# A change to a kernel

A Trainium2 kernel in raw Bass. Each change is traced through the code before it is run; then its result is given, and at the end why.

## The inputs

From the reference program:

~~~python
kernel_name = 'mk_seq_postln_d4_jaxref_r8_f6d7b0'
~~~

The reference program's inputs, by name, type and shape:

~~~text
L0_attn_X: float32 [8, 512, 128]
L0_attn_W_in: float32 [128, 384]
L0_attn_b_in: float32 [384]
L0_attn_W_out: float32 [128, 128]
L0_attn_b_out: float32 [128]
L0_attn_gamma: float32 [128]
L0_attn_beta: float32 [128]
L0_ffn_gate_w: float32 [8, 128]
L0_ffn_expert_bias: float32 [8]
L0_ffn_w1: float32 [8, 128, 352]
L0_ffn_w2: float32 [8, 352, 128]
L0_ffn_w3: float32 [8, 128, 352]
L1_attn_W_attn: float32 [128, 384]
L1_attn_b_attn: float32 [384]
L1_attn_W_proj: float32 [128, 128]
L1_attn_b_proj: float32 [128]
L1_attn_temperature: float32 [1]
L1_ffn_w1_w: float32 [512, 128]
L1_ffn_w1_s: float32 [512]
L1_ffn_w2_w: float32 [512, 128]
L1_ffn_w2_s: float32 [512]
L1_ffn_h1_w: float32 [512, 512]
L1_ffn_h1_s: float32 [512]
L1_ffn_h2_w: float32 [512, 512]
L1_ffn_h2_s: float32 [512]
L1_ffn_w3_w: float32 [128, 512]
L1_ffn_w3_s: float32 [128]
L2_attn_wq: float32 [128, 128]
L2_attn_wk: float32 [128, 128]
L2_attn_wv: float32 [128, 128]
L2_ffn_router: float32 [128, 8]
L2_ffn_experts_gate: float32 [8, 128, 64]
L2_ffn_experts_up: float32 [8, 128, 64]
L2_ffn_experts_down: float32 [8, 64, 128]
L2_ffn_shared_gate: float32 [128, 128]
L2_ffn_shared_up: float32 [128, 128]
L2_ffn_shared_down: float32 [128, 128]
L3_attn_Wqkv: float32 [128, 384]
L3_attn_Wo: float32 [128, 128]
L3_attn_bo: float32 [128]
L3_ffn_router_w: float32 [8, 128]
L3_ffn_w1: float32 [8, 512, 128]
L3_ffn_b1: float32 [8, 512]
L3_ffn_w2: float32 [8, 128, 512]
L3_ffn_b2: float32 [8, 128]
~~~

## The kernel

This version passes the check below. Parts that the changes do not touch are left out, as marked.

~~~python
import concourse.bass as bass
from concourse import mybir
from contextlib import ExitStack, contextmanager
FP32 = mybir.dt.float32
F32R = mybir.dt.float32r
ACT = mybir.ActivationFunctionType
ALU = mybir.AluOpType
AX = mybir.AxisListType
B, S, D = 8, 512, 128
P = 128
NT = S // P
H, DH = 16, 8
HG = 4
NG = H // HG
NGRP = B * NG
R = 32
EPS = 1e-5
SHIFT = 3 * DH
def within(index, count):
    return not isinstance(index, int) or 0 <= index < count
@contextmanager
def cleared(nc, semaphores):
    yield
    with nc.Block() as block:
        @block.sync
        def _(sp):
# ... lines 27 to 35 left out
    nc.vector.tensor_scalar(var_eps[:, :], mean_var[:, :, 1], EPS, None, ALU.add).then_inc(ready, 1)
def attention_phase(nc, name, x_sb, dram, const, rope, causal, alibi, pre_norm, residual, prefetch):
    ctx, used = ExitStack(), []
    with ctx:
        def sb(label, shape, dt=FP32):
            return ctx.enter_context(nc.sbuf_tensor(f"{name}_{label}", shape, dt))
        def sem(label):
            used.append(ctx.enter_context(nc.semaphore(f"{name}_{label}")))
# ... lines 44 to 50 stand in the diff
        exp_scale = 1.0 if alibi else DH ** -0.5
        w_qkv = sb("w_qkv", [P, 3 * D])
        w_out = sb("w_out", [P, D])
        b_out = sb("b_out", [P, D])
        b_qkv = sb("b_qkv", [P, 3 * D]) if has_bias else None
        tables = sb("tables", [P, 2, NT, D]) if rope else None
        q_scale = sb("q_scale", [P, 1]) if alibi else None
        gamma = sb("gamma", [P, 2]) if pre_norm else None
        x_in = sb("x_in", [P, NT, D])
# ... lines 60 to 66 left out
        bias_cols = sb("bias_cols", [P, NG * NT * HG * 2]) if alibi else None
        v_stage = sb("v_stage", [P, 2, NT, D])
        v_heads = sb("v_heads", [P, NT, H, R])
        q_cat = [sb(f"q_cat{i}", [P, NT, HG, R]) for i in range(NCAT)]
        k_cat = [sb(f"k_cat{i}", [P, NT, HG, R]) for i in range(NCAT)]
        k_maskT = [sb(f"k_maskT{i}", [P, HG, S], F32R) for i in range(NG)]
        qT = [sb(f"qT{i}", [P, S], F32R) for i in range(2)]
        q_shiftT = [sb(f"q_shiftT{i}", [P, S], F32R) for i in range(2)]
        probs = [sb(f"probs{i}", [P, HG, PL]) for i in range(2)]
        neg_max = [sb(f"neg_max{i}", [P, NT, HG]) for i in range(2)]
        outT = sb("outT", [P, S])
        r_sum = sb("r_sum", [P, NT, HG])
        heads = sb("heads", [P, NT, D])
        headsT = sb("headsT", [P, S])
        y = sb("y", [P, NT, D])
        stats = sb("stats", [P, NT, 6])
        stats0 = y[:, :, :].rearrange("p t c -> p (t c)")[:, 0:6 * B * NT].rearrange("p (t k) -> p t k", k=6)
        mean_var = sb("mean_var", [P, NT, 2])
        var_eps = sb("var_eps", [P, NT])
        rstd = sb("rstd", [P, NT])
# ... lines 87 to 96 stand in the diff
        columns_set = sem("columns_set")
        x_in_ready = sem("x_in_ready")
        xT_psum, xT_ready = sem("xT_psum"), sem("xT_ready")
        qkv_psum, qkv_ready = sem("qkv_psum"), sem("qkv_ready")
        q_rotated, k_rotated = sem("q_rotated"), sem("k_rotated")
        passed = sem("passed")
        cats_ready = sem("cats_ready")
        v_ready = sem("v_ready")
        kT_psum, kT_ready = sem("kT_psum"), sem("kT_ready")
        qT_psum, qT_ready = sem("qT_psum"), sem("qT_ready")
        s1_psum, max_done = sem("s1_psum"), sem("max_done")
        shift_ready = sem("shift_ready")
        qs_psum, qs_ready = sem("qs_psum"), sem("qs_ready")
        st_psum, exp_done = sem("st_psum"), sem("exp_done")
        acc_psum, outT_ready = sem("acc_psum"), sem("outT_ready")
        out_psum, heads_ready = sem("out_psum"), sem("heads_ready")
        hT_psum, hT_ready = sem("hT_psum"), sem("hT_ready")
        y_psum, y_ready = sem("y_psum"), sem("y_ready")
        var_ready, rstd_ready = sem("var_ready"), sem("rstd_ready")
        ctx.enter_context(cleared(nc, used))
# ... lines 117 to 125 stand in the diff
            at = UNITS * g + q - LAG
            return at // UNITS, at % UNITS // NT, at % NT
        @block.sync
        def _(sp):
            tiles = {"w_qkv": w_qkv, "w_out": w_out, "b_out": b_out, "b_qkv": b_qkv,
                     "gamma": gamma, "q_scale": q_scale, "bias_cols": bias_cols}
            for key in dram["loads"]:
                sp.dma_start(tiles[key][:, :], dram[key]).then_inc(loaded, 16)
# ... lines 134 to 139 left out
        def run(engine, body):
            body(0)
            body(1)
            with engine.Fori(2, B) as b:
                body(b)
            body(B)
            body(B + 1)
# ... lines 147 to 176 stand in the diff
                            if q == 0:
                                pe.wait_ge(kT_ready, G + 1)
                                pe.wait_ge(qT_ready, G + 1)
                            if later(n, 2):
                                pe.wait_ge(max_done, n - 1)
                            k_len = P * (t + 1) if causal else S
                            m = nc.tensor.matmul(s1[t % 2][:, 0:k_len], qT[g % 2][:, t * P:(t + 1) * P],
                                                 k_maskT[g][:, j, 0:k_len], start=True, stop=not causal)
                            if causal:
                                m = nc.tensor.matmul(s1[t % 2][:, t * P:k_len], ident_r[:, :], mask_qk[:, :],
                                                     start=False, stop=True)
# ... lines 188 to 203 stand in the diff
                                m = nc.tensor.matmul(bank[:, 0:P], ident_r[:, :], mask_kq[:, :], start=False, stop=True)
                            m.then_inc(st_psum, 1)
                        if q in V_AT and within(G - 2, NGRP):
# ... lines 207 to 216 stand in the diff
                                m = nc.tensor.matmul(
                                    acc[R * j:R * j + R, S - lens[kt]:S], v_heads[:, kt, (g - 2) % NG * HG + j, :],
                                    probs[g % 2][:, j, offs[kt]:offs[kt] + lens[kt]],
                                    start=(kt == 0), stop=(kt == NT - 1), tile_position=(0, R * j))
                            if kt == NT - 1:
# ... lines 222 to 253 stand in the diff
            act.wait_ge(loaded, ALL_LOADED)
            def body(b):
                g0 = (b - 1) * NG
# ... lines 257 to 263 stand in the diff
                            nc.scalar.activation(q_shiftT[(g - 1) % 2][:, :], misc[:, :], ACT.Copy).then_inc(qs_ready, 1)
                        hg, j, kt = second_pass(g, q)
                        GU = g0 + hg
                        if within(GU, NGRP):
                            n = GU * UNITS + NT * j + kt
                            act.wait_ge(st_psum, n + 1)
# ... lines 270 to 298 stand in the diff
                            if pre_norm:
                                nc.scalar.activation(xT[:, :], misc[:, :], ACT.Identity, bias=gamma[:, 1:2],
# ... lines 301 to 307 stand in the diff
                            nc.scalar.activation(headsT[:, :], misc[:, :], ACT.Copy).then_inc(hT_ready, 1)
            run(act, body)
        @block.gpsimd
        def _(pool):
            pool.wait_ge(loaded, ALL_LOADED)
            if pre_norm:
                pool.wait_ge(stats0_ready, 1)
# ... lines 315 to 323 left out
            def stack(b, g):
                G = b * NG + g
                q, k = (qk_rot[:, n, :, g * HG * DH:(g + 1) * HG * DH].rearrange("p t (j d) -> p t j d", j=HG)
                        for n in range(2))
                qc, kc = q_cat[g % NCAT], k_cat[g % NCAT]
# ... lines 329 to 331 left out
                if later(G, NCAT):
                    pool_wait(qs_psum, G - NCAT + 1)
# ... lines 334 to 340 left out
            def rotate_keys(b):
                pool_wait(qkv_ready, (b + 1) * NT)
# ... lines 343 to 348 left out
            def place_v(b, slot):
                if later(b, 1):
                    pool_wait(acc_psum, b * NG)
# ... lines 352 to 370 left out
        def _(dve):
            V = nc.vector
            for c in q_cat + k_cat:
                V.memset(c[:, :, :, :], 0.0)
            dve.drain()
            for c in q_cat:
                V.memset(c[:, :, :, SHIFT + 2:SHIFT + 4], 1.0)
            for c in k_cat:
# ... lines 379 to 381 left out
            if alibi:
                cols = bias_cols[:, :].rearrange("p (g t j r) -> p g t j r", g=NG, t=NT, j=HG)
                for g in range(NG):
                    V.tensor_copy(k_cat[g][:, :, :, SHIFT + 2:SHIFT + 4], cols[:, g])
                    V.tensor_scalar(q_cat[g][:, :, :, SHIFT + 4:SHIFT + 6], cols[:, g], -1.0, None, ALU.mult)
# ... lines 387 to 400 left out
            def rows_in(b):
                if later(b, 1):
                    dve.wait_ge(xT_psum, b)
                if not pre_norm:
                    V.tensor_copy(x_in[:, :, :], x_sb[:, bass.ts(b, NT), :]).then_inc(x_in_ready, 1)
                    return
                for t in range(NT):
                    tt = b * NT + t
                    m = V.tensor_scalar(x_in[:, t, :], x_sb[:, tt, :], norm0[:, tt, 0:1], rstd0[:, tt, :],
                                        ALU.subtract, ALU.mult)
                m.then_inc(x_in_ready, 1)
            def take_qkv(b, t):
                dve.wait_ge(qkv_psum, b * NT + t + 1)
                if t == 0 and later(b, 1):
                    dve.wait_ge(k_rotated, b)
                if t == 0 and later(b, 2):
                    dve.wait_ge(v_ready, b - 1)
                v_dst = v_stage[:, b % 2, t, :]
                if has_bias:
                    V.tensor_tensor(qk[:, t, :, :], misc[:, 0:2 * D], b_qkv[:, 0:2 * D], ALU.add)
                    V.tensor_tensor(v_dst, misc[:, 2 * D:3 * D], b_qkv[:, 2 * D:3 * D], ALU.add).then_inc(qkv_ready, 1)
                else:
                    V.tensor_copy(qk[:, t, :, :], misc[:, 0:2 * D])
                    V.tensor_copy(v_dst, misc[:, 2 * D:3 * D]).then_inc(qkv_ready, 1)
            def rotate_queries(b, piece):
                if piece == 0:
                    if later(b, 1):
                        dve.wait_ge(cats_ready, b * NG)
                    dve.wait_ge(qkv_ready, (b + 1) * NT)
                    if rope:
                        V.tensor_tensor(qk_rot[:, 0, :, :], qk[:, :, 0, :], tables[:, 0, :, :], ALU.mult)
                    else:
                        V.tensor_scalar(qk_rot[:, 0, :, :], qk[:, :, 0, :], q_scale[:, 0:1], None,
                                        ALU.mult).then_inc(q_rotated, 1)
                elif rope and piece < 3:
                    o = piece - 1
                    V.tensor_tensor(q_tmp[:, :, o::2], qk[:, :, 0, 1 - o::2], tables[:, 1, :, o::2], ALU.mult)
                elif rope:
                    dve.drain()
                    V.tensor_tensor(qk_rot[:, 0, :, :], qk_rot[:, 0, :, :], q_tmp[:, :, :], ALU.add).then_inc(q_rotated, 1)
                elif piece == 1:
                    V.tensor_copy(qk_rot[:, 1, :, :], qk[:, :, 1, :]).then_inc(k_rotated, 1)
            def heads_out(b, g, G):
# ... lines 444 to 450 stand in the diff
                V.tensor_tensor(
                    heads[:, :, hg * HG * DH:(hg + 1) * HG * DH].rearrange("p t (j d) -> p t j d", j=HG),
                    slots[:, :, :, 0:DH], r_sum[:, :, :].unsqueeze(3).to_broadcast([P, NT, HG, DH]),
                    ALU.mult).then_inc(heads_ready, 1)
            def add_and_norm(a, step):
                if step == 0:
                    dve.wait_ge(y_psum, a + 1)
                    V.scalar_tensor_tensor(y[:, :, :], x_sb[:, bass.ts(a, NT), :], residual, misc_t, ALU.mult,
                                           ALU.add).then_inc(y_ready, 1)
                if step == 1:
                    dve.drain()
                    V.tensor_tensor(y[:, :, :], y[:, :, :], b_out[:, :].unsqueeze(1).to_broadcast([P, NT, D]), ALU.add)
                if step in (2, 3):
                    if step == 2:
                        dve.drain()
                    for t in (2 * step - 4, 2 * step - 3):
                        V.bn_stats(stats[:, t, :], y[:, t, :])
                if step == 4:
                    dve.drain()
                    for t in range(NT):
                        V.bn_aggr(mean_var[:, t, :], stats[:, t, :])
                if step == 5:
                    dve.drain()
                    V.tensor_scalar(var_eps[:, :], mean_var[:, :, 1], EPS, None, ALU.add).then_inc(var_ready, 1)
            def body(b):
                g0 = (b - 1) * NG
                for g in range(NG):
                    G = g0 + g
                    for q in range(UNITS):
                        if (g, q) == (0, 1) and within(b, B):
                            rows_in(b)
                        if within(G, NGRP):
                            j, t = q // NT, q % NT
                            V_in = s1[t % 2][:, 0:P * (t + 1) if causal else S]
                            dve.wait_ge(s1_psum, G * UNITS + q + 1)
                            V.tensor_reduce(neg_max[g % 2][:, t, j:j + 1], V_in, AX.X, ALU.max,
                                            negate=True).then_inc(max_done, 1)
                            if q == UNITS - 1:
                                dve.drain()
                                qc = q_cat[g % NCAT]
                                V.tensor_copy(qc[:, :, :, SHIFT].bitcast(F32R), neg_max[g % 2][:, :, :])
                                dve.drain()
                                V.tensor_tensor(qc[:, :, :, SHIFT + 1], neg_max[g % 2][:, :, :], qc[:, :, :, SHIFT],
                                                ALU.subtract).then_inc(shift_ready, 1)
                        if q == 2 and within(G - 3, NGRP):
# ... lines 496 to 507 stand in the diff
                                            rstd[:, t:t + 1], ALU.subtract, ALU.mult)
            run(dve, body)
            dve.drain()
E8, TOP = 8, 2
HID0 = 352
KT0 = [128, 128, 96]
HT3 = 4
# ... lines 515 to 559 left out
def experts_phase(nc, kind, x_sb, weights, const, I, loaded_now):
    ctx, used = ExitStack(), []
    with ctx:
        def sb(label, shape, dt=FP32):
            return ctx.enter_context(nc.sbuf_tensor(f"{kind}_{label}", shape, dt))
        def pb(label, shape=(P, S)):
            return ctx.enter_context(nc.psum_tensor(f"{kind}_{label}", list(shape), FP32))
        def sem(label):
            used.append(ctx.enter_context(nc.semaphore(f"{kind}_{label}")))
# ... lines 569 to 571 left out
        ident, neg_half = const["ident"], const["neg_half"]
        router, rank = sb("router", [P, E8]), sb("rank", [P, NT * E8])
        small = [(router, f"{kind}_router"), (rank, "rank_rows")]
        if m0:
# ... lines 576 to 582 left out
            UNITS, STEPS = E8 * len(KT0), E8
            x_scaled = [sb(f"x_scaled{i}", [P, NT, D]) for i in range(2)]
            xeT = [sb(f"xeT{i}", [P, S]) for i in range(2)]
            outT = sb("outT", [P, S])
            hid = [sb(f"hid{i}", [P, S]) for i in range(len(KT0))]
            xe_bank, accT = pb("xe_bank"), pb("accT")
        if m2:
# ... lines 590 to 592 left out
            UNITS = STEPS = E8 // 2 + 1
            hid = [sb(f"hid{i}", [P, S]) for i in range(UNITS)]
# ... lines 595 to 597 left out
        if m3:
# ... lines 599 to 602 left out
            UNITS, STEPS = E8 * HT3, E8 + 1
            hid = [[sb(f"hid{i}_{j}", [P, S]) for j in range(HT3)] for i in range(2)]
            hid_bank = [pb(f"hid_bank{i}") for i in range(4)]
            out_banks = [pb(f"out_bank{i}") for i in range(2)]
            acc = sb("acc", [P, NT, D])
# ... lines 608 to 610 left out
        misc = pb("misc")
        misc_t = misc[:, :].rearrange("p (t c) -> p t c", t=NT)
        logits = misc[:, 0:NT * E8].rearrange("p (t e) -> p t e", t=NT)
        x_in, xT_new, xT = sb("x_in", [P, NT, D]), sb("xT_new", [P, S]), sb("xT", [P, S])
# ... lines 615 to 623 left out
        x_in_ready, xT_psum, xT_new_ready = sem("x_in_ready"), sem("xT_psum"), sem("xT_new_ready")
# ... lines 625 to 631 left out
        acc_psum, outT_ready = sem("acc_psum"), sem("outT_ready")
# ... lines 633 to 636 left out
        ctx.enter_context(cleared(nc, used))
        block = ctx.enter_context(nc.Block())
# ... lines 639 to 642 left out
        def _(sp):
# ... lines 644 to 647 left out
        def some(index, count):
            return within(index, count)
        @block.tensor
        def _(pe):
            pe.wait_ge(loaded, ALL_LOADED)
            last = [None]
            def take_misc():
                if last[0] is not None:
                    pe.wait_ge(*last[0])
            def transposes(views_, full, done):
                take_misc()
                for t in range(NT):
                    m = nc.tensor.transpose(views_[t][0], views_[t][1], ident[:, :])
                m.then_inc(full, 1)
                last[0] = done
            def front(c, s):
                if s == 1 and some(c, B):
                    pe.wait_ge(x_in_ready, c + 1)
                    transposes([(misc_t[:, t, :], x_in[:, t, :]) for t in range(NT)], xT_psum, (xT_new_ready, c + 1))
                if s == 2 and some(c, B):
                    take_misc()
# ... lines 669 to 672 left out
                    last[0] = (logits_read, c + 1)
            def coefficients_down(m):
                pe.wait_ge(now_ready, m + 1)
                transposes([(misc[0:E8, t * P:(t + 1) * P], coef_now[:, t, :]) for t in range(NT)],
                           coefT_psum, (coefT_ready, m + 1))
            def products_m0(m, k, E):
                e, ht = k // 3, k % 3
                n = m * UNITS + k
# ... lines 681 to 684 left out
                for w, bank in ((w1, g_bank), (w3, u_bank)):
                    last_mm = nc.tensor.matmul(bank[k % 2][0:KT0[ht], :], w[:, e, ht * P:ht * P + KT0[ht]],
                                               xeT[e % 2][:, :], start=True, stop=True)
                last_mm.then_inc(hid_psum, 1)
            def second_m0(m, k):
                e, ht = k // 3, k % 3
                pe.wait_ge(hid_ready, m * UNITS + k + 1)
                if k == 0 and (not isinstance(m, int) or m >= 1):
                    pe.wait_ge(outT_ready, m)
                mm = nc.tensor.matmul(accT[:, :], w2[0:KT0[ht], e, ht, :], hid[ht][0:KT0[ht], :],
                                      start=(k == 0), stop=(k == UNITS - 1))
                mm.then_inc(hid_used, 1)
            def body_m0(c):
                m = c - 1
                if not isinstance(c, int):
                    last[0] = (logits_read, c)
                for s in range(STEPS):
                    E = m * E8 + s
                    for ht in range(3):
# ... lines 704 to 706 left out
                        if ht == 1 and some(E + 1, B * E8):
# ... lines 708 to 710 left out
                            for t in range(NT):
                                mm = nc.tensor.transpose(xe_bank[:, t * P:(t + 1) * P], x_scaled[(s + 1) % 2][:, t, :],
                                                         ident[:, :])
# ... lines 714 to 716 left out
                    if s == 1 and some(c - 2, B):
                        pe.wait_ge(outT_ready, c - 1)
                        transposes([(misc_t[:, t, :], outT[:, t * P:(t + 1) * P]) for t in range(NT)],
                                   y_psum, (y_read, c - 1))
                    front(c, s)
                if some(m, B):
                    second_m0(m, UNITS - 1)
            def body_m2(c):
                m = c - 1
                if not isinstance(c, int):
                    last[0] = (logits_read, c)
                def second(k):
                    pe.wait_ge(hid_ready, m * UNITS + k + 1)
                    if k == 0 and (not isinstance(m, int) or m >= 1):
                        pe.wait_ge(outT_ready, m)
                    mm = nc.tensor.matmul(out_bank[:, :], down[:, k, :], hid[k][:, :], start=(k == 0), stop=(k == UNITS - 1))
# ... lines 733 to 735 left out
                for s in range(STEPS):
                    n = m * UNITS + s
                    if some(m, B):
                        if not isinstance(n, int) or n >= 2:
                            pe.wait_ge(hid_ready, n if s == 0 else n - 1)
                        for w, bank in ((gate, g_bank), (up, u_bank)):
                            mm = nc.tensor.matmul(bank[s % 2][:, :], w[:, s, :], xT[:, :], start=True, stop=True)
# ... lines 743 to 753 left out
                    if s == 1 and some(c - 2, B):
                        pe.wait_ge(outT_ready, c - 1)
                        transposes([(misc_t[:, t, :], y_T[:, t * P:(t + 1) * P]) for t in range(NT)],
                                   y_psum, (y_read, c - 1))
                    front(c, s)
                if some(m, B):
                    second(UNITS - 1)
            def body_m3(c):
                m = c - 1
                if not isinstance(c, int):
                    last[0] = (logits_read, c)
                if some(m, B):
                    coefficients_down(m)
                for s in range(STEPS):
                    for i in range(HT3):
                        k = HT3 * s + i
                        if s < E8 and some(m, B):
                            n = m * UNITS + k
# ... lines 772 to 775 left out
                        if s >= 1 and some(m, B):
                            e, E = s - 1, m * E8 + s - 1
                            if i == 0:
                                pe.wait_ge(act_done, m * UNITS + HT3 * s)
                                if not isinstance(E, int) or E >= 2:
                                    pe.wait_ge(out_read, E - 1)
                            for kt in range(HT3):
                                mm = nc.tensor.matmul(out_banks[e % 2][:, i * D:(i + 1) * D],
                                                      hid[e % 2][kt][:, i * P:(i + 1) * P], w2[:, e, kt, :],
                                                      start=(kt == 0), stop=(kt == HT3 - 1))
                            if i == NT - 1:
                                mm.then_inc(hid_used, 1)
                    if s == 0 and some(m, B):
                        take_misc()
                        for t in range(NT):
                            mm = nc.tensor.matmul(misc_t[:, t, :], coefT[:, t * P:(t + 1) * P], b2[:, :],
                                                  start=True, stop=True)
                        mm.then_inc(base_psum, 1)
                        last[0] = (base_read, m + 1)
# ... lines 795 to 803 left out
        def _(act):
            act.wait_ge(loaded, ALL_LOADED)
            def front(c, s):
                if s == 1 and some(c, B):
                    act.wait_ge(xT_psum, c + 1)
                    if not m0 and (not isinstance(c, int) or c >= 1):
                        act.wait_ge(now_ready, c)
                    nc.scalar.activation(xT_new[:, :], misc[:, :], ACT.Copy).then_inc(xT_new_ready, 1)
                if s == 3 and some(c, B):
                    act.wait_ge(logits_read, c + 1)
                    nc.scalar.activation(prob[:, :, :], prob[:, :, :], ACT.Exp).then_inc(exp_ready, 1)
            def body(c):
                m = c - 1
                if not m0 and some(m, B):
                    act.wait_ge(coefT_psum, m + 1)
                    nc.scalar.activation(coefT[:, :], misc[0:E8, :], ACT.Copy).then_inc(coefT_ready, 1)
                for s in range(STEPS):
                    if m0:
                        E = m * E8 + s
                        for ht in range(3):
                            k = 3 * s + ht
                            n = m * UNITS + k
                            if k == 1 and some(c - 2, B):
                                act.wait_ge(acc_done, UNITS * (c - 1))
                                if not isinstance(c, int) or c - 2 >= 1:
                                    act.wait_ge(y_psum, c - 2)
                                nc.scalar.activation(outT[:, :], accT[:, :], ACT.Copy).then_inc(outT_ready, 1)
# ... lines 831 to 836 left out
                            if ht == 1 and some(E + 1, B * E8):
# ... lines 838 to 840 left out
                                nc.scalar.activation(xeT[(s + 1) % 2][:, :], xe_bank[:, :], ACT.Copy).then_inc(xeT_ready, 1)
                    if m2:
                        n = m * UNITS + s
                        if s == 0 and some(c - 2, B):
                            act.wait_ge(acc_done, UNITS * (c - 1))
                            if not isinstance(c, int) or c - 2 >= 1:
                                act.wait_ge(y_psum, c - 2)
                            nc.scalar.activation(y_T[:, :], out_bank[:, :], ACT.Copy).then_inc(outT_ready, 1)
# ... lines 849 to 853 left out
                        if s < E8 // 2 and some(m, B):
                            v = m * (E8 // 2) + s
                            act.wait_ge(c_psum, v + 1)
                            if not isinstance(v, int) or v >= 1:
                                act.wait_ge(hid_ready, m * UNITS + s)
                            nc.scalar.activation(c_rows[:, :], c_bank[:, :], ACT.Copy).then_inc(c_read, 1)
                    if m3 and s < E8:
                        for i in range(HT3):
                            k = HT3 * s + i
                            n = m * UNITS + k
# ... lines 864 to 879 left out
        def _(pool):
# ... lines 881 to 886 left out
        def _(dve):
# ... lines 888 to 890 left out
            def route(c):
# ... lines 892 to 905 left out
                for chosen in (best, second):
# ... lines 907 to 916 left out
                    if chosen is best:
# ... lines 918 to 944 left out
            def rows_in(c):
                if some(c, B):
                    if not isinstance(c, int) or c >= 1:
                        dve.wait_ge(xT_psum, c)
                    nc.vector.tensor_copy(x_in[:, :, :], x_sb[:, bass.ts(c, NT), :]).then_inc(x_in_ready, 1)
# ... lines 950 to 957 left out
            def tail(c, s):
                if s == 1 and some(c - 2, B):
                    x_rows = x_sb[:, bass.ts(c - 2, NT), :]
                    if not m3:
                        dve.wait_ge(y_psum, c - 1)
                        nc.vector.tensor_tensor(y[:, :, :], misc_t, x_rows, ALU.add).then_inc(y_read, 1)
# ... lines 964 to 971 left out
            def body(c):
                m = c - 1
                if not m0 and some(m, B):
                    dve.wait_ge(xT_new_ready, m + 1)
                    if not isinstance(m, int) or m >= 1:
                        dve.wait_ge(hid_psum, m * UNITS)
# ... lines 978 to 980 left out
                if m3:
                    if some(c - 2, B):
                        dve.drain()
                        nc.vector.tensor_copy(y[:, :, :], acc[:, :, :])
                        dve.drain()
                for s in range(STEPS):
                    if s == 0:
                        rows_in(c)
                    if m0:
                        E = m * E8 + s
                        for ht in range(3):
                            k = 3 * s + ht
                            n = m * UNITS + k
# ... lines 994 to 1001 left out
                    if m2 and some(m, B):
                        n = m * UNITS + s
# ... lines 1004 to 1015 left out
                    if m3 and some(m, B):
                        if s == 0:
                            dve.wait_ge(base_psum, m + 1)
                            nc.vector.tensor_tensor(acc[:, :, :], misc_t, x_sb[:, bass.ts(m, NT), :],
                                                    ALU.add).then_inc(base_read, 1)
                        else:
                            dve.drain()
                            dve.wait_ge(hid_used, m * E8 + s)
                            for t in range(NT):
                                mm = nc.vector.scalar_tensor_tensor(
                                    acc[:, t, :], out_banks[(s - 1) % 2][:, t * D:(t + 1) * D],
                                    coef[:, m * NT + t, s - 1:s], acc[:, t, :], ALU.mult, ALU.add)
# ... lines 1028 to 1036 left out
def ffn1_phase(nc, x_sb, weights, const, I, loaded_now):
    ctx, used = ExitStack(), []
    with ctx:
        def sb(label, shape, dt=FP32):
            return ctx.enter_context(nc.sbuf_tensor(f"f1_{label}", shape, dt))
        def sem(label):
            used.append(ctx.enter_context(nc.semaphore(f"f1_{label}")))
# ... lines 1044 to 1050 left out
        ident, neg_half = const["ident"], const["neg_half"]
        x_in, xT = sb("x_in", [P, NT, D]), sb("xT", [P, S])
# ... lines 1053 to 1057 left out
        banks = [ctx.enter_context(nc.psum_tensor(f"f1_bank{i}", [P, S], FP32)) for i in range(6)]
        misc = ctx.enter_context(nc.psum_tensor("f1_misc", [P, S], FP32))
        out_bank = ctx.enter_context(nc.psum_tensor("f1_out_bank", [P, S], FP32))
        out_t = out_bank[:, :].rearrange("p (t c) -> p t c", t=NT)
        loaded = sem("loaded")
        x_in_ready, xT_psum, xT_ready = sem("x_in_ready"), sem("xT_psum"), sem("xT_ready")
# ... lines 1064 to 1068 left out
        ctx.enter_context(cleared(nc, used))
        block = ctx.enter_context(nc.Block())
# ... lines 1071 to 1073 left out
        def _(sp):
# ... lines 1075 to 1077 left out
        def _(pe):
            pe.wait_ge(loaded, ALL_LOADED)
            def transpose_x(c):
                pe.wait_ge(x_in_ready, c + 1)
                for t in range(NT):
                    m = nc.tensor.transpose(misc[:, t * P:(t + 1) * P], x_in[:, t, :], ident[:, :])
                m.then_inc(xT_psum, 1)
            def first(c):
                pe.wait_ge(xT_ready, c + 1)
                for o in range(HT1):
# ... lines 1088 to 1090 left out
                    for w, bank in ((w1, 0), (w2, 1)):
                        m = nc.tensor.matmul(banks[2 * (o % 2) + bank][:, :], w[:, o * P:(o + 1) * P], xT[:, :],
# ... lines 1093 to 1130 left out
        def _(act):
            act.wait_ge(loaded, ALL_LOADED)
            def copy_xT(c):
                act.wait_ge(xT_psum, c + 1)
                if not isinstance(c, int) or c >= 1:
                    act.wait_ge(gu_psum, c * HT1)
                nc.scalar.activation(xT[:, :], misc[:, :], ACT.Copy).then_inc(xT_ready, 1)
# ... lines 1138 to 1166 left out
        def _(pool):
# ... lines 1168 to 1171 left out
        def _(dve):
            dve.wait_ge(loaded, ALL_LOADED)
            def rows_in(c):
                if not isinstance(c, int) or c >= 1:
                    dve.wait_ge(xT_psum, c)
                nc.vector.tensor_copy(x_in[:, :, :], x_sb[:, bass.ts(c, NT), :]).then_inc(x_in_ready, 1)
# ... lines 1178 to 1211 left out
def attention2_phase(nc, x_sb, const, I, prefetch):
    ctx, used = ExitStack(), []
    with ctx:
        def sb(label, shape, dt=FP32):
            return ctx.enter_context(nc.sbuf_tensor(f"a2_{label}", shape, dt))
        def pb(label):
            return ctx.enter_context(nc.psum_tensor(f"a2_{label}", [P, S], FP32))
        def sem(label):
            used.append(ctx.enter_context(nc.semaphore(f"a2_{label}")))
            return used[-1]
        ident, ident_r, mask_qk, neg_half = (const[k] for k in ("ident", "ident_r", "mask_qk", "neg_half"))
        SCALE = D ** -0.5
        w_qkv, tables = sb("w_qkv", [P, 3 * D]), sb("tables", [P, 2, NT, D])
        x_in, xT = sb("x_in", [P, NT, D]), sb("xT", [P, S])
        qk, qk_rot, qk_tmp = sb("qk", [P, NT, 2, D]), sb("qk_rot", [P, 2, NT, D]), sb("qk_tmp", [P, NT, D])
        v = sb("v", [P, 2, NT, D])
        qT, kT = sb("qT", [P, S]), sb("kT", [P, S])
# ... lines 1229 to 1235 left out
        misc, out_bank = pb("misc"), pb("out_bank")
        loaded, prefetched = sem("loaded"), sem("prefetched")
        x_in_ready, xT_psum, xT_ready = sem("x_in_ready"), sem("xT_psum"), sem("xT_ready")
        qkv_psum, qkv_ready, rotated = sem("qkv_psum"), sem("qkv_ready"), sem("rotated")
        qT_psum, qT_ready, kT_psum, kT_ready = sem("qT_psum"), sem("qT_ready"), sem("kT_psum"), sem("kT_ready")
# ... lines 1241 to 1244 left out
        ctx.enter_context(cleared(nc, used))
        block = ctx.enter_context(nc.Block())
        ALL_LOADED = 32
        @block.sync
        def _(sp):
# ... lines 1250 to 1263 left out
        def _(pe):
            pe.wait_ge(loaded, ALL_LOADED)
            def body(b):
                a = b - 1
                for s in range(6):
                    if s == 0 and within(b, B):
                        pe.wait_ge(x_in_ready, b + 1)
                        if not isinstance(b, int) or b >= 1:
                            pe.wait_ge(kT_ready, b)
                        for t in range(NT):
                            m = nc.tensor.transpose(misc[:, t * P:(t + 1) * P], x_in[:, t, :], ident[:, :])
                        m.then_inc(xT_psum, 1)
                    if s < NT and within(a, B):
                        n = a * NT + s
                        if s == 0:
                            pe.wait_ge(qT_ready, a + 1)
                            pe.wait_ge(kT_ready, a + 1)
# ... lines 1281 to 1286 left out
                    if s in (1, 2) and within(b, B):
                        for t in (2 * s - 2, 2 * s - 1):
                            n = b * NT + t
                            if t == 0:
                                pe.wait_ge(xT_ready, b + 1)
                            if not isinstance(n, int) or n >= 2:
                                pe.wait_ge(qkv_ready, n - 1)
# ... lines 1294 to 1314 left out
                    if s == 5 and within(b, B):
                        pe.wait_ge(rotated, b + 1)
                        for n, (full, done) in enumerate(((qT_psum, xT_ready), (kT_psum, qT_ready))):
                            pe.wait_ge(done, b + 1)
                            for t in range(NT):
                                m = nc.tensor.transpose(misc[:, t * P:(t + 1) * P], qk_rot[:, n, t, :], ident[:, :])
                            m.then_inc(full, 1)
            phase(pe, body)
        @block.scalar
        def _(act):
            act.wait_ge(loaded, ALL_LOADED)
            def body(b):
                a = b - 1
                for s in range(6):
                    if s == 0 and within(b, B):
                        act.wait_ge(xT_psum, b + 1)
                        if not isinstance(b, int) or b >= 1:
                            act.wait_ge(qkv_psum, b * NT)
                        nc.scalar.activation(xT[:, :], misc[:, :], ACT.Copy).then_inc(xT_ready, 1)
# ... lines 1334 to 1343 left out
                    if s in (1, 2) and within(b, B):
                        for t in (2 * s - 2, 2 * s - 1):
# ... lines 1346 to 1351 left out
                            nc.scalar.activation(v[:, b % 2, t, :], qkv_bank[t % 2][:, 2 * D:3 * D],
                                                 ACT.Copy).then_inc(qkv_ready, 1)
                    if 1 <= s <= NT and within(a, B):
# ... lines 1355 to 1358 left out
                        nc.scalar.activation(probsT[t % 2][:, 0:(t + 1) * P], pT_bank[t % 2][:, 0:(t + 1) * P],
                                             ACT.Copy).then_inc(pT_ready, 1)
                    if s == 5 and within(b, B):
                        for dst, full, done in ((qT, qT_psum, qT_ready), (kT, kT_psum, kT_ready)):
                            act.wait_ge(full, b + 1)
                            if not isinstance(b, int) or b >= 1:
                                act.wait_ge(s_psum, b * NT)
                            nc.scalar.activation(dst[:, :], misc[:, :], ACT.Copy).then_inc(done, 1)
            phase(act, body)
        @block.gpsimd
        def _(pool):
# ... lines 1370 to 1373 left out
        def _(dve):
            dve.wait_ge(loaded, ALL_LOADED)
            def body(b):
                a, V = b - 1, nc.vector
                for s in range(6):
                    if s == 0 and within(b, B):
                        if not isinstance(b, int) or b >= 1:
                            dve.wait_ge(xT_psum, b)
                        V.tensor_copy(x_in[:, :, :], x_sb[:, bass.ts(b, NT), :]).then_inc(x_in_ready, 1)
# ... lines 1383 to 1404 left out
                    if s == 3 and within(b, B):
                        dve.wait_ge(qkv_ready, (b + 1) * NT)
                        if not isinstance(b, int) or b >= 1:
                            dve.wait_ge(kT_psum, b)
# ... lines 1409 to 1471 left out
def program(nc, I, out, stages):
    ctx = ExitStack()
    with ctx:
        def sb(label, shape, dt=FP32):
            return ctx.enter_context(nc.sbuf_tensor(label, shape, dt))
# ... lines 1477 to 1484 left out
        loaded = ctx.enter_context(nc.semaphore("x_loaded"))
        converted = ctx.enter_context(nc.semaphore("consts_converted"))
        stored = ctx.enter_context(nc.semaphore("stored"))
        x_rows = I["x"].rearrange("(t p) c -> p t c", p=P)
        with nc.Block() as block:
            @block.sync
            def _(sp):
# ... lines 1492 to 1496 left out
            def _(dve):
# ... lines 1498 to 1503 left out
        def heads(name, loads, rope, alibi, **how):
# ... lines 1505 to 1530 left out
        with nc.Block() as block:
            @block.sync
            def _(sp):
# ... lines 1534 to 1548 left out
~~~

## The check

Each version is built for the chip and then run in the instruction-level simulator with its race detector on. The run must end, and the outputs must be finite and agree with the reference within bounds. A version can fail by a data race, a semaphore race, a deadlock, NaN or inf, wrong values, a read of memory that it has not written, or a refusal by the build. The simulator fills memory that was never written with NaN and refuses most reads of bytes that still belong to an earlier tile.

## Change 1, to the kernel above

~~~diff
--- before.py
+++ after.py
@@ -44,7 +44,6 @@
             return used[-1]
         has_bias = "b_qkv" in dram
         NCAT = NG
-        STR = NT
         lens = [S - P * kt if causal else S for kt in range(NT)]
         offs = [sum(lens[:kt]) for kt in range(NT)]
         PL = sum(lens)
@@ -87,10 +86,10 @@
         ident, head_mask, ident_r, mask_qk, mask_kq, neg_half = (
             const[k] for k in ("ident", "head_mask", "ident_r", "mask_qk", "mask_kq", "neg_half"))
         s1 = [ctx.enter_context(nc.psum_tensor(f"{name}_s1_{i}", [P, S], FP32)) for i in range(2)]
-        st = [ctx.enter_context(nc.psum_tensor(f"{name}_st_{i}", [P, S], FP32)) for i in range(STR)]
+        st = [ctx.enter_context(nc.psum_tensor(f"{name}_st_{i}", [P, S], FP32)) for i in range(3)]
         acc = ctx.enter_context(nc.psum_tensor(f"{name}_acc", [P, S], FP32))
-        misc = ctx.enter_context(nc.psum_tensor(f"{name}_misc", [P, S], FP32))
-        misc_t, acc_t = (m[:, :].rearrange("p (t c) -> p t c", t=NT) for m in (misc, acc))
+        turn, misc = (ctx.enter_context(nc.psum_tensor(f"{name}_{n}", [P, S], FP32)) for n in ("turn", "misc"))
+        turn_t, misc_t = (m[:, :].rearrange("p (t c) -> p t c", t=NT) for m in (turn, misc))
         loaded = sem("loaded")
         prefetched = sem("prefetched")
         stats0_ready, norm0_ready = sem("stats0_ready"), sem("norm0_ready")
@@ -117,9 +116,14 @@
         block = ctx.enter_context(nc.Block())
         ALL_LOADED = 16 * (len(dram["loads"]) + (1 if rope else 0))
         UNITS = HG * NT
-        LAG = UNITS + 4
-        V_AT = (9, 11, 12, 14)
-        QKV_AT = ((0, 12), (0, 14), (1, 9), (1, 11))
+        LAG = UNITS + 5
+        BODY = NG * UNITS
+        ST_BANK = [p % 3 for p in range(BODY - 1)] + [1]
+        K_AT = (4, 5, 7, 9)
+        V_AT = (8, 10, 12, 14)
+        QKV_AT = ((0, 9), (0, 11), (0, 13), (1, 7))
+        def bank_since(p):
+            return next(d for d in range(1, BODY) if ST_BANK[p - d] == ST_BANK[p])
         def later(index, first):
             return not isinstance(index, int) or index >= first
         def second_pass(g, q):
@@ -147,30 +151,29 @@
         @block.tensor
         def _(pe):
             pe.wait_ge(loaded, ALL_LOADED)
-            last = [None]
-            def take_misc():
-                if last[0] is not None:
-                    pe.wait_ge(*last[0])
-            def transposes(tiles, full, bank=misc_t):
+            last = {"turn": None, "misc": None}
+            def take(bank):
+                if last[bank] is not None:
+                    pe.wait_ge(*last[bank])
+            def transposes(bank, tiles, full, done):
+                take(bank)
                 for t in range(NT):
-                    m = nc.tensor.transpose(bank[:, t, :], tiles[t], ident[:, :])
+                    m = nc.tensor.transpose((turn_t if bank == "turn" else misc_t)[:, t, :], tiles[t], ident[:, :])
                 m.then_inc(full, 1)
-            def through_misc(tiles, full, done):
-                take_misc()
-                transposes(tiles, full)
-                last[0] = done
+                last[bank] = done
             def stacked(cat):
                 return [cat[:, t, :, :].rearrange("p j r -> p (j r)") for t in range(NT)]
             def body(b):
                 g0 = (b - 1) * NG
                 if not isinstance(b, int):
-                    last[0] = (qT_ready, g0 + 1)
+                    last.update(turn=(qT_ready, g0 + 1), misc=(qs_ready, g0 - 1))
                 for g in range(NG):
                     G = g0 + g
                     for q in range(UNITS):
                         if q == 1 and within(G - 3, NGRP):
                             pe.wait_ge(outT_ready, G - 2)
-                            transposes([outT[:, t * P:(t + 1) * P] for t in range(NT)], out_psum, acc_t)
+                            transposes("turn", [outT[:, t * P:(t + 1) * P] for t in range(NT)], out_psum,
+                                       (heads_ready, G - 2))
                         if within(G, NGRP):
                             j, t = q // NT, q % NT
                             n = G * UNITS + q
@@ -188,16 +191,17 @@
                             m.then_inc(s1_psum, 1)
                         if q == 2 and within(G - 1, NGRP):
                             pe.wait_ge(shift_ready, G)
-                            through_misc(stacked(q_cat[(g - 1) % NCAT]), qs_psum, (qs_ready, G))
+                            transposes("misc", stacked(q_cat[(g - 1) % NCAT]), qs_psum, (qs_ready, G))
                         hg, j, kt = second_pass(g, q)
                         GU = g0 + hg
                         if within(GU, NGRP):
                             n = GU * UNITS + NT * j + kt
                             if j == 0 and kt == 0:
                                 pe.wait_ge(qs_ready, GU + 1)
-                            bank = st[kt % STR]
-                            if later(n, STR):
-                                pe.wait_ge(exp_done, n - STR + 1)
+                            p = UNITS * g + q
+                            bank = st[ST_BANK[p]]
+                            if later(n, bank_since(p)):
+                                pe.wait_ge(exp_done, n - bank_since(p) + 1)
                             m = nc.tensor.matmul(bank[:, 0:lens[kt]], k_maskT[hg % NG][:, j, kt * P:(kt + 1) * P],
                                                  q_shiftT[hg % 2][:, S - lens[kt]:S], start=True, stop=not causal)
                             if causal:
@@ -207,10 +211,8 @@
                             kt = V_AT.index(q)
                             pe.wait_ge(exp_done, (G - 1) * UNITS - NT + kt + 1)
                             if kt == 0:
-                                if within(G + 1, NGRP):
-                                    pe.wait_ge(kT_ready, G + 2)
-                                else:
-                                    pe.wait_ge(heads_ready, G - 2)
+                                if later(G, 3):
+                                    pe.wait_ge(outT_ready, G - 2)
                                 if g == 2:
                                     pe.wait_ge(v_ready, b)
                             for j in range(HG):
@@ -222,32 +224,30 @@
                                 m.then_inc(acc_psum, 1)
                         if q == 4 and within(G + 1, NGRP):
                             pe.wait_ge(cats_ready, G + 2)
-                            if later(G, 3):
-                                pe.wait_ge(heads_ready, G - 2)
-                            transposes(stacked(k_cat[(g + 1) % NCAT]), kT_psum, acc_t)
-                        if q == 7 and within(G + 1, NGRP):
-                            through_misc(stacked(q_cat[(g + 1) % NCAT]), qT_psum, (qT_ready, G + 2))
-                        if (g, q) == (0, 10) and within(b, B):
+                            transposes("turn", stacked(k_cat[(g + 1) % NCAT]), kT_psum, (kT_ready, G + 2))
+                        if q == 12 and within(G + 1, NGRP):
+                            transposes("turn", stacked(q_cat[(g + 1) % NCAT]), qT_psum, (qT_ready, G + 2))
+                        if (g, q) == (0, 6) and within(b, B):
                             pe.wait_ge(x_in_ready, b + 1)
-                            through_misc([x_in[:, t, :] for t in range(NT)], xT_psum, (xT_ready, b + 1))
+                            transposes("misc", [x_in[:, t, :] for t in range(NT)], xT_psum, (xT_ready, b + 1))
                         if (g, q) in QKV_AT and within(b, B):
                             t = QKV_AT.index((g, q))
                             if t == 0:
                                 pe.wait_ge(xT_ready, b + 1)
-                            take_misc()
+                            take("misc")
                             nc.tensor.matmul(misc[:, 0:3 * D], xT[:, t * P:(t + 1) * P], w_qkv[:, :],
                                              start=True, stop=True).then_inc(qkv_psum, 1)
-                            last[0] = (qkv_ready, b * NT + t + 1)
+                            last["misc"] = (qkv_ready, b * NT + t + 1)
+                        if (g, q) == (2, 6) and within(b - 2, B):
+                            pe.wait_ge(heads_ready, NG * (b - 1))
+                            transposes("misc", [heads[:, t, :] for t in range(NT)], hT_psum, (hT_ready, b - 1))
                         if (g, q) == (2, 9) and within(b - 2, B):
-                            pe.wait_ge(heads_ready, NG * (b - 1))
-                            through_misc([heads[:, t, :] for t in range(NT)], hT_psum, (hT_ready, b - 1))
-                        if (g, q) == (2, 12) and within(b - 2, B):
-                            take_misc()
+                            take("misc")
                             for t in range(NT):
                                 m = nc.tensor.matmul(misc_t[:, t, :], headsT[:, t * P:(t + 1) * P], w_out[:, :],
                                                      start=True, stop=True)
                             m.then_inc(y_psum, 1)
-                            last[0] = (y_ready, b - 1)
+                            last["misc"] = (y_ready, b - 1)
             run(pe, body)
         @block.scalar
         def _(act):
@@ -257,7 +257,7 @@
                 for g in range(NG):
                     G = g0 + g
                     for q in range(UNITS):
-                        if q == 3 and within(G - 1, NGRP):
+                        if q == 2 and within(G - 1, NGRP):
                             act.wait_ge(qs_psum, G)
                             if later(G, 3):
                                 act.wait_ge(st_psum, UNITS * (G - 2))
@@ -270,29 +270,29 @@
                             if j == 0 and kt == 0 and later(GU, 2):
                                 act.wait_ge(acc_psum, GU - 1)
                             nc.scalar.activation(probs[hg % 2][:, j, offs[kt]:offs[kt] + lens[kt]],
-                                                 st[kt % STR][:, 0:lens[kt]], ACT.Exp,
+                                                 st[ST_BANK[UNITS * g + q]][:, 0:lens[kt]], ACT.Exp,
                                                  scale=exp_scale).then_inc(exp_done, 1)
-                        if q in (5, 6, 7, 8) and within(G + 1, NGRP):
-                            j = q - 5
+                        if q in K_AT and within(G + 1, NGRP):
+                            j = K_AT.index(q)
                             if j == 0:
                                 act.wait_ge(kT_psum, G + 2)
                                 if later(G, NG - 1):
                                     act.wait_ge(st_psum, UNITS * (G - 2))
-                            m = nc.scalar.activation(k_maskT[(g + 1) % NG][:, j, :], acc[:, :], ACT.Copy,
+                            m = nc.scalar.activation(k_maskT[(g + 1) % NG][:, j, :], turn[:, :], ACT.Copy,
                                                      scale=head_mask[:, j:j + 1])
                             if j == HG - 1:
                                 m.then_inc(kT_ready, 1)
-                        if q == 9 and within(G + 1, NGRP):
+                        if q == 12 and within(G + 1, NGRP):
                             act.wait_ge(qT_psum, G + 2)
                             if later(G, 1):
                                 act.wait_ge(s1_psum, UNITS * G)
-                            nc.scalar.activation(qT[(g + 1) % 2][:, :], misc[:, :], ACT.Copy).then_inc(qT_ready, 1)
+                            nc.scalar.activation(qT[(g + 1) % 2][:, :], turn[:, :], ACT.Copy).then_inc(qT_ready, 1)
                         if q == 15 and within(G - 2, NGRP):
                             act.wait_ge(acc_psum, G - 1)
                             if later(G, 3):
                                 act.wait_ge(out_psum, G - 2)
                             nc.scalar.activation(outT[:, :], acc[:, :], ACT.Copy).then_inc(outT_ready, 1)
-                        if (g, q) == (0, 11) and within(b, B):
+                        if (g, q) == (0, 7) and within(b, B):
                             act.wait_ge(xT_psum, b + 1)
                             if later(b, 1):
                                 act.wait_ge(qkv_psum, b * NT)
@@ -301,7 +301,7 @@
                                                      scale=gamma[:, 0:1]).then_inc(xT_ready, 1)
                             else:
                                 nc.scalar.activation(xT[:, :], misc[:, :], ACT.Copy).then_inc(xT_ready, 1)
-                        if (g, q) == (2, 10) and within(b - 2, B):
+                        if (g, q) == (2, 7) and within(b - 2, B):
                             act.wait_ge(hT_psum, b - 1)
                             if later(b, 3):
                                 act.wait_ge(y_psum, b - 2)
@@ -444,7 +444,7 @@
                 dve.wait_ge(out_psum, G - 2)
                 if g == 3 and later(b, 2):
                     dve.wait_ge(hT_psum, b - 1)
-                slots = acc_t.rearrange("p t (j r) -> p t j r", j=HG)
+                slots = turn_t.rearrange("p t (j r) -> p t j r", j=HG)
                 V.reciprocal(r_sum[:, :, :], slots[:, :, :, DH])
                 dve.drain()
                 hg = (g - 3) % NG
@@ -496,12 +496,12 @@
                             heads_out(b, g, G)
                         if (g, q - 1) in QKV_AT and within(b, B):
                             take_qkv(b, QKV_AT.index((g, q - 1)))
-                        if g == 1 and q >= 12 and within(b, B):
-                            rotate_queries(b, q - 12)
+                        if g == 1 and 9 <= q < 13 and within(b, B):
+                            rotate_queries(b, q - 9)
                         if within(b - 2, B):
-                            add_and_norm(b - 2, UNITS * (g - 2) + q - 13)
-                        if g == 3 and q in (6, 8, 10, 12) and within(b - 2, B):
-                            t = q // 2 - 3
+                            add_and_norm(b - 2, UNITS * (g - 2) + q - 10)
+                        if g == 3 and q in (4, 6, 8, 10) and within(b - 2, B):
+                            t = q // 2 - 2
                             if t == 0:
                                 dve.wait_ge(rstd_ready, b - 1)
                             V.tensor_scalar(x_sb[:, (b - 2) * NT + t, :], y[:, t, :], mean_var[:, t, 0:1],
~~~

### Trace

1. Hunks in order.
- `STR` goes.
- PSUM: `st` has 3 banks instead of 4, and a new bank `turn` joins `acc` and `misc`.
- `LAG` becomes 21. `BODY`, `ST_BANK`, `K_AT` and `bank_since` are new. `V_AT` and `QKV_AT` move.
- PE: `last` becomes a dict, `transposes` takes a bank name, and the output, key and query transposes use `turn`.
- PE scores: bank by position, with a matching `exp_done` wait.
- PE V step: new `outT_ready` wait, old `kT_ready`/`heads_ready` waits removed.
- PE: q, x, heads and y work moves to other positions.
- ACT: shift copy at q=2, key copies at `K_AT`, query copy at q=12, xT at (0,7), headsT at (2,7).
- DVE: `slots` reads `turn_t`; rotation starts at (1,9), add-and-norm at (2,10), the final norm at (3,4).

2. Space and names. The banks are s1 2 + st 3 + acc 1 + turn 1 + misc 1 = 8, each [128, 512] fp32, one 2 KiB bank. That fills PSUM exactly. SBUF tensors are unchanged. The printed uses of `STR`, `acc_t`, `through_misc` and `take_misc` in this phase are all replaced. `turn` is read by ACT and DVE only, which may read PSUM.

3. Does the bank table stay consistent across the body edge? `ST_BANK` for p=60..63 is 0,1,2,1, and for p=0..2 it is 0,1,2. `bank_since(63)`=2 (p=61). For p=0, indices -1, -2, -3, -4 give 1,2,1,0, so 4. For p=1 it is 2 (index -1 is bank 1). For p=2 it is 4 (p=62). For p=3 it is 3. The unit number n rises by one per position, also across bodies, so `exp_done >= n - d + 1` means exactly that the last user's exp is done. ACT uses `st[ST_BANK[UNITS * g + q]]` at the same p. At the start, in body 1, p=21 has n=0 and d=3, and `later(0, 3)` is false, with nothing earlier to protect. The smallest d is 2, so PE never waits on an exp that ACT issues later.

4. Second pass with LAG 21: group G-1 starts at q=5 and ends at q=4 of the next group. `qs_ready` G comes from ACT at q=2, after PE's transposes at q=2. PE at q=2 needs `shift_ready` G, issued by DVE at q=15 of the group before. The q_shiftT slot last served G-3, covered by `st_psum >= UNITS*(G-2)`.

5. V step: at q=8 with kt=0, PE waits `exp_done >= (G-1)*16 - 3`, which is unit j=3, kt=0 of group G-2, issued at (g,1). kt=3 needs (g,4). All precede q=8 on ACT. probs WAR: the exp of GU=G-1 at q=5 waits `acc_psum >= GU-1`, whose increment came at q=14 of the previous group.

6. Is `acc` protected without the removed waits? It now holds only V products. Group G-2 overwrites group G-3, read by ACT's outT copy, whose `outT_ready` reaches G-2. The new wait is `outT_ready, G - 2` for G≥3; G=2 has no predecessor. ACT issues that copy at q=15 of the previous group, so no cycle forms. The old heads read moved to `turn`.

7. `turn`, middle trip G=10: q=1 takes `qT_ready` 11 and writes out. DVE at q=2 reads and raises `heads_ready` to 8. q=4 takes `heads_ready` 8 and writes keys. ACT copies at q=4,5,7,9 and raises `kT_ready` to 12. q=12 takes `kT_ready` 12 and writes queries; ACT at q=12 follows. The last readers all sit behind a wait. In DVE's `heads_out` the increment rides on the later tensor_tensor, after the reciprocal and a drain, so both reads are covered.

8. Loop reset: `turn=(qT_ready, g0 + 1)`. The last query transpose of the previous body has G=g0-1, done count g0+1. `misc=(qs_ready, g0 - 1)`: after (2,9) the last misc user is (3,2), with count G=g0-1. Both match. Body 8 after the loop inherits register expressions. For `turn` it is the same `(qT_ready, G + 2)` that the passing version carried; read with b=7 it is 29. For `misc` it is `(qs_ready, G)`, 27 at b=7. With b=8 the former would demand 33, above the 32 ever reached, and the earlier version's pass excludes that value.

9. `misc` sequence, body b: (0,2) qs; (0,6) x; QKV at (0,9), (0,11), (0,13); (1,2) qs; (1,7) QKV; (2,2) qs; (2,6) heads; (2,9) y; (3,2) qs. The readers are ACT (0,2), (0,7), DVE (0,10), (0,12), (0,14), ACT (1,2), DVE (1,8), ACT (2,2), (2,7), DVE (2,10), ACT (3,2). Each comes before the next taker's position, and `take` waits each one. hT at (2,6) needs `heads_ready` 4(b-1), which DVE issues at (2,2). headsT reuse waits `y_psum` b-2.

10. k_maskT[(g+1)%4] held group G-3, and ACT waits `st_psum >= 16(G-2)` for G≥3. qT[(g+1)%2] held group G-1, and the wait is `s1_psum >= 16G`. Query transposes at q=12 still follow `cats_ready` G+2 from q=4. DVE rewrites q_cat's shift columns only after `s1_psum` for that group, so after its transpose.

11. DVE: `take_qkv` for t=3 at (1,8) precedes rotation at (1,9). Piece 0 waits `qkv_ready`, and piece 3 at (1,12) drains. Add-and-norm steps 0..5 run (2,10)..(2,15) with their drains. The norm at (3,4) waits `rstd_ready`, whose producer is in left-out lines and needs `var_ready` from (2,15).

12. Could the earlier rotation deadlock? Piece 0 at (1,9) waits `cats_ready >= 4b`, so stack(b-1,3), which waits `qs_psum >= 4b-4`, reached at (0,2) of body b. That is early enough on its own. `place_v(b-1)` waits `acc_psum >= 4(b-1)`, reached at (1,14). If Pool queued place_v ahead of that stack, DVE stopped at (1,9) would hold PE at the first pass of (1,12), short of (1,14). With the old position (1,12) PE could still reach (1,14). The Pool call order is left out, so the printed lines show no cycle. This is a remaining risk.

13. End: G=32 and above makes no first pass. V at G=33 waits `outT_ready` 31; out transposes at G=34 follow outT 32; heads at (2,6) of body 9 wait 32, reached at (2,2). Counts close.

14. Weighing: no printed line shows a fault. The riskiest new access is the V product into `acc` without the old waits, closed by `pe.wait_ge(outT_ready, G - 2)`. Bank reuse at the body edge is closed by `bank_since`. The only open doubt is Pool's unseen order against the rotation at (1,9). The forecast is a pass.

Verdict before the run: it passes the check (chance of passing: 79 in 100).

### Result

The version passed the check.

## Why change 1 passed

A near version deadlocked:

~~~text
DeadlockException: Deadlock detected!
simulate(): machine quiescent with 38 timeline(s) still parked — deadlock:
  core 0 I-106: parked on SemWait { wait: SyncWait { sync_type: semaphore, id: 112, ant_name: Some("a0_qkv_ready"), wait_mode: sem_ge_imm, wait_value: Some(3), wait_reg: None }, receive_overhead_ns: 29 }
  core 0 I-1735: parked on SemWait { wait: SyncWait { sync_type: semaphore, id: 118, ant_name: Some("a0_kT_psum"), wait_mode: sem_ge_imm, wait_value: Some(1), wait_reg: None }, receive_overhead_ns: 8 }
[cut]
~~~

From that version to this one:

~~~diff
--- before.py
+++ after.py
@@ -122,5 +122,5 @@
         K_AT = (4, 5, 7, 9)
         V_AT = (8, 10, 12, 14)
-        QKV_AT = ((0, 9), (0, 12), (0, 15), (1, 7))
+        QKV_AT = ((0, 9), (0, 11), (0, 13), (1, 7))
         def bank_since(p):
             return next(d for d in range(1, BODY) if ST_BANK[p - d] == ST_BANK[p])
~~~

Each projection is consumed one position later in the same group: `if (g, q - 1) in QKV_AT and within(b, B): take_qkv(b, QKV_AT.index((g, q - 1)))`. Since `for q in range(UNITS)` stops at 15, a projection placed at q=15 would need q=16, which never comes. This version's `QKV_AT = ((0, 9), (0, 11), (0, 13), (1, 7))` puts the four takers at (0,10), (0,12), (0,14) and (1,8), all of which exist.

The near version had (0,15) as entry 2. PE issues that projection and sets `last["misc"]` to (`qkv_ready`, 3) for b=0. DVE never calls `take_qkv(0, 2)`, so `qkv_ready` stays at 2. At (1,7) `take("misc")` waits for 3. That is the message's I-106 on `a0_qkv_ready` with `wait_value: Some(3)`. I-1735, on `a0_kT_psum` with value 1, is likely ACT waiting at (3,4) for key transposes that PE never reaches.

The deciding rule comes from the code: a loop bound against a q - 1 lookup. The message confirms the count. The other changed entry, (0,12), has its taker at (0,13) and is not the cause.

On a chip. No chip run of this version is shown, and a pass in the simulator leaves that open.

The trace in hindsight. Step 9 decided it: its readers "DVE (0,10), (0,12), (0,14)" and "DVE (1,8)" are exactly the takers that the near version lacks for one projection. It listed them without asking whether every q + 1 stays inside `range(UNITS)`, so the fragile edge was met but not named; step 14 called the `acc` reuse riskiest instead. Step 12's doubt about Pool's call order rested on left-out lines, and step 11 left the `rstd_ready` producer unseen; the pass settles both for the simulator. Step 8 excluded b=8 for the inherited expression by the earlier version's pass, an inference about the builder and not a printed line.

To carry over. When a table of issue positions is moved and another engine looks it up at q - 1, list the consumer's position for every entry and check that it lies inside the loop range; an entry at the last q loses its consumer and its semaphore count.
